# A change to a kernel

A Trainium2 kernel in Tile for eight cores. Each change is traced through the code before it is run; then its result is given, and at the end why.

## The inputs

From the reference program:

~~~python
kernel_name = 'mk_macaron_d1_jaxref_r4_16e6c2'
_drawn_inputs = setup_float32
def setup_float32(seed: int=0):
    np.random.seed(seed)
    _w = jnp.asarray
    def _L0_attn_setup():
        import jax, jax.numpy as jnp
        import numpy as np
        B, T, C = (4, 1024, 256)
        H = 16
        LS = 64
        EPS = 1e-06
        def rmsnorm(x, w):
            xf = x.astype(jnp.float32)
            y = xf * jax.lax.rsqrt(jnp.mean(xf * xf, axis=-1, keepdims=True) + EPS)
            return y.astype(x.dtype) * w
        key = jax.random.key(0)
        k1, k2, k3 = jax.random.split(key, 3)
        x = jax.random.normal(k1, (B, T, C), dtype=jnp.float32)
        w_qkv = jax.random.normal(k2, (C, 3 * C), dtype=jnp.float32) * (1.0 / np.sqrt(C))
        ln_w = jnp.ones((C,), dtype=jnp.float32)
        w_proj = jax.random.normal(k3, (C, C), dtype=jnp.float32) * (1.0 / np.sqrt(C))
        return {'x': x, 'w_qkv': w_qkv, 'ln_w': ln_w, 'w_proj': w_proj}
    _L0_attn_in = _L0_attn_setup()
    def _L0_ffn_setup():
        import jax, jax.numpy as jnp
        import numpy as np
        B, S, H = (4, 512, 256)
        E, K = (8, 2)
        I_R, I_S = (4 * H, 8 * H)
        CAP_FACTOR = 1.25
        SCALE = 1.0
        key = jax.random.key(0)
        ks = jax.random.split(key, 9)
        std = 0.02
        return {'x': jax.random.normal(ks[0], (B, S, H), jnp.float32), 'router_w': std * jax.random.normal(ks[1], (E, H), jnp.float32), 'rg': std * jax.random.normal(ks[2], (E, H, I_R), jnp.float32), 'ru': std * jax.random.normal(ks[3], (E, H, I_R), jnp.float32), 'rd': std * jax.random.normal(ks[4], (E, I_R, H), jnp.float32), 'sg': std * jax.random.normal(ks[5], (H, I_S), jnp.float32), 'su': std * jax.random.normal(ks[6], (H, I_S), jnp.float32), 'sd': std * jax.random.normal(ks[7], (I_S, H), jnp.float32)}
    _L0_ffn_in = _L0_ffn_setup()
    _d = {'L0_attn_x': _L0_attn_in['x'], 'L0_attn_w_qkv': _L0_attn_in['w_qkv'], 'L0_attn_ln_w': _L0_attn_in['ln_w'], 'L0_attn_w_proj': _L0_attn_in['w_proj'], 'L0_ffn_router_w': _L0_ffn_in['router_w'], 'L0_ffn_rg': _L0_ffn_in['rg'], 'L0_ffn_ru': _L0_ffn_in['ru'], 'L0_ffn_rd': _L0_ffn_in['rd'], 'L0_ffn_sg': _L0_ffn_in['sg'], 'L0_ffn_su': _L0_ffn_in['su'], 'L0_ffn_sd': _L0_ffn_in['sd']}
    _x0 = _d['L0_attn_x']
    _d['L0_attn_x'] = jax.random.normal(jax.random.fold_in(jax.random.key(0), 1), (2, 2048, 256), dtype=_x0.dtype)
    del _x0
    return _d
def setup_float32(seed=0):
    import zlib
    import numpy as np
    out = dict(_drawn_inputs(seed))
    spreads = {'L0_attn_ln_w': (1.0, 0.2)}
    factors = {'L0_ffn_router_w': 3.758, 'L0_ffn_rg': 3.293, 'L0_ffn_ru': 3.254, 'L0_ffn_rd': 3.248}
    for name, (base, spread) in spreads.items():
        noise = np.random.default_rng([zlib.crc32(name.encode()), seed]).standard_normal(out[name].shape)
        drawn = base * np.exp(spread * noise) if base else spread * noise
        out[name] = jnp.asarray(drawn.astype(out[name].dtype))
    for name, factor in factors.items():
        out[name] = (out[name] * factor).astype(out[name].dtype)
    return out
def setup_inputs():
    return {k: jnp.asarray(v).astype(jnp.bfloat16) for k, v in setup_float32(0).items()}
~~~

## The kernel

This version passes the check below.

~~~python
from contextlib import nullcontext
import numpy as np
import ml_dtypes
import concourse.bass as bass
from concourse import mybir
from concourse.replica_groups import get_cc_xor_peer_info
F32 = mybir.dt.float32
BF = mybir.dt.bfloat16
FH = mybir.dt.float16
I32 = mybir.dt.int32
U32 = mybir.dt.uint32
ALU = mybir.AluOpType
ACTF = mybir.ActivationFunctionType
AX = mybir.AxisListType.X
GROUPS = [list(range(8))]
CORE = ("core_a", "core_b", "hbm")
EPS_LN = 1e-5
EPS_ATT = 1e-6
EPS_MOE = float(np.finfo(np.float32).eps)
NEG = -1e30
def input_shard_spec():
    return {
        "L0_attn_x": ("core_a", ("core_b", "hbm"), None),
        "L0_ffn_rg": (CORE, None, None),
        "L0_ffn_ru": (CORE, None, None),
        "L0_ffn_rd": (CORE, None, None),
    }
def _constants():
    p = np.arange(128)
    e8 = np.arange(8)
    ident = np.eye(128, dtype=np.float32)
    tri2 = (p[:, None] <= p[None, :]).astype(np.float32) - 1.0 - 4096.0 * ident
    ones = np.ones((128, 128), np.float32)
    osel = np.zeros((128, 32), np.float32)
    for t in range(4):
        for e in range(8):
            osel[t * 8 + e, e * 4 + t] = 1.0
    before = np.zeros((128, 15, 4, 8), np.float32)
    for t1 in range(4):
        for e in range(8):
            for r in range(15):
                for t in range(4):
                    if 4 * (r - 7) + t1 < t:
                        before[t1 * 8 + e, r, t, e] = 1.0
    cb = np.concatenate([ident, tri2, ones, osel, before.reshape(128, 480)], axis=1).astype(ml_dtypes.bfloat16)
    q = p % 64
    causal1 = np.where(np.arange(64)[None, :] <= q[:, None], 0.0, NEG)
    causal = np.tile(causal1, (1, 8))
    basel = np.zeros((128, 8, 2, 64), np.float32)
    for k in range(64):
        basel[k, :, :, k] = 1.0
    for a in range(8):
        for h2 in range(2):
            basel[64 + 2 * a + h2, a, h2, :] = 1.0
            basel[80 + 2 * a + h2, a, h2, :] = 1.0
    caust = np.zeros((128, 128), np.float32)
    caust[0:64, :] = np.where(np.arange(64)[:, None] <= (np.arange(128) % 64)[None, :], 0.0, NEG)
    ca = np.concatenate([causal, basel.reshape(128, 1024), np.tile(caust, (1, 4))], axis=1).astype(
        ml_dtypes.bfloat16
    )
    hm = (p[:, None] // 16 == np.arange(8)[None, :]).astype(np.float32)
    hmask = np.repeat(hm, 64, axis=1)
    iota0 = np.broadcast_to(p[None, :].astype(np.float32), (128, 128))
    rowid = 32.0 * p[:, None] + np.arange(32)[None, :] - 2048.0
    ch = np.concatenate([ident, iota0, rowid, hmask], axis=1).astype(np.float16)
    scan = np.ones((32,), np.float32)
    scan[0] = 0.0
    ebase = np.tile(640.0 * e8, 4)
    cf = np.concatenate(
        [
            np.broadcast_to(scan[None, :], (128, 32)),
            np.broadcast_to(np.arange(5.0)[None, :], (128, 5)),
            np.broadcast_to(ebase[None, :], (128, 32)),
            np.broadcast_to(e8[None, :].astype(np.float32), (128, 8)),
            np.full((128, 8), -0.5),
            np.ones((128, 128)),
        ],
        axis=1,
    ).astype(np.float32)
    return [np.ascontiguousarray(a) for a in (cb, ca, ch, cf)]
def kernel(tc, ins, outs):
    nc = tc.nc
    x_in = ins["L0_attn_x"]
    out = outs[0]
    cb_np, ca_np, ch_np, cf_np = _constants()
    cb_d = nc.inline_tensor(cb_np, name="const_bf")
    ca_d = nc.inline_tensor(ca_np, name="const_at")
    ch_d = nc.inline_tensor(ch_np, name="const_h")
    cf_d = nc.inline_tensor(cf_np, name="const_f")
    with (
        tc.sbuf_pool(name="const", bufs=1) as cp,
        tc.sbuf_pool(name="wts", bufs=1) as wp,
        tc.sbuf_pool(name="per", bufs=1) as pp,
        tc.sbuf_pool(name="work", bufs=2) as wk,
        tc.psum_pool(name="ps", bufs=2) as ps,
    ):
        pid = nc.vector.partition_id()
        xb = pp.tile([128, 4, 256], BF, name="xb")
        xv = x_in[0].rearrange("(t p) c -> p t c", p=128)
        nc.sync.dma_start(out=xb[:, 0:2], in_=xv[:, 0:2])
        nc.sync.dma_start(out=xb[:, 2:4], in_=xv[:, 2:4])
        cb = cp.tile([128, cb_np.shape[1]], BF, name="cb")
        nc.scalar.dma_start(out=cb[:], in_=cb_d[:, :])
        cf = cp.tile([128, cf_np.shape[1]], F32, name="cf")
        nc.scalar.dma_start(out=cf[:], in_=cf_d[:, :])
        ch = cp.tile([128, ch_np.shape[1]], FH, name="ch")
        nc.scalar.dma_start(out=ch[:], in_=ch_d[:, :])
        ident = cb[:, 0:128]
        tri2 = cb[:, 128:256]
        ones = cb[:, 256:384]
        oselc = cb[0:32, 384:416]
        beforec = cb[0:32, 416:896]
        identh = ch[:, 0:128]
        iota0 = ch[:, 128:256]
        rowid = ch[:, 256:288]
        hmaskc = ch[:, 288:800]
        scanm = cf[:, 0:32]
        iota5 = cf[:, 32:37]
        ebase = cf[:, 37:69]
        iota8 = cf[:, 69:77]
        mhalf = cf[:, 77:85]
        onesf = cf[:, 85:213]
        rw = cp.tile([8, 256], BF, name="rw")
        nc.sync.dma_start(out=rw[:], in_=ins["L0_ffn_router_w"][:, :])
        lnw = cp.tile([128, 2], BF, name="lnw")
        nc.scalar.dma_start(out=lnw[:], in_=ins["L0_attn_ln_w"].rearrange("(k p) -> p k", p=128))
        w_sg = wp.tile([128, 2, 2048], BF, name="w_sg")
        w_su = wp.tile([128, 2, 2048], BF, name="w_su")
        w_sd = wp.tile([128, 16, 256], BF, name="w_sd")
        w_rg = wp.tile([128, 2, 1024], BF, name="w_rg")
        w_ru = wp.tile([128, 2, 1024], BF, name="w_ru")
        w_rd = wp.tile([128, 8, 256], BF, name="w_rd")
        w_qkv = wp.tile([128, 2, 768], BF, name="w_qkv")
        w_pr = wp.tile([128, 2, 256], BF, name="w_pr")
        ca = cp.tile([128, ca_np.shape[1]], BF, name="ca")
        causal = ca[:, 0:512]
        basel = ca[0:96, 512:1536].rearrange("p (a c) -> p a c", a=8)
        baser = ca[:, 1536:2048].rearrange("p (t c) -> p t c", t=4)
        sg_v = ins["L0_ffn_sg"].rearrange("(k p) i -> p k i", p=128)
        su_v = ins["L0_ffn_su"].rearrange("(k p) i -> p k i", p=128)
        for c in range(4):
            s = slice(c * 512, (c + 1) * 512)
            nc.sync.dma_start(out=w_sg[:, :, s], in_=sg_v[:, :, s])
            nc.sync.dma_start(out=w_su[:, :, s], in_=su_v[:, :, s])
        def hold(w, src):
            nc.gpsimd.tensor_copy(w[(slice(0, 1), 0, slice(0, 1))], src)
        def load_routed(src):
            for w, n in ((w_rg, "rg"), (w_ru, "ru"), (w_rd, "rd")):
                hold(w, src)
                nc.sync.dma_start(out=w[:], in_=ins["L0_ffn_" + n][0].rearrange("(k p) i -> p k i", p=128))
        def load_rest(src):
            hold(w_sd, src)
            nc.sync.dma_start(out=w_sd[:], in_=ins["L0_ffn_sd"].rearrange("(k p) i -> p k i", p=128))
            hold(w_qkv, src)
            nc.sync.dma_start(out=w_qkv[:], in_=ins["L0_attn_w_qkv"].rearrange("(k p) i -> p k i", p=128))
            hold(w_pr, src)
            nc.sync.dma_start(out=w_pr[:], in_=ins["L0_attn_w_proj"].rearrange("(k p) i -> p k i", p=128))
            nc.gpsimd.tensor_copy(ca[0:1, 0:1], src)
            nc.sync.dma_start(out=ca[:], in_=ca_d[:, :])
        scr = cp.tile([128, 1], F32, name="scr")
        zeros = cp.tile([128, 512], BF, name="zeros")
        nc.vector.memset(zeros[:], 0.0)
        def warm(n):
            wps = ps.tile([128, 512], F32, name="wps", tag="gu", bufs=6)
            for _ in range(n):
                nc.tensor.matmul(wps[:], zeros[:, 0:128], zeros[:], start=True, stop=True)
        nc.scalar.activation(scr[:], zeros[:, 0:1], ACTF.Silu)
        rwT = cp.tile([128, 2, 8], BF, name="rwT")
        rsum = cp.tile([128, 8], F32, name="rsum")
        osel = cp.tile([32, 4], BF, name="osel")
        before = cp.tile([32, 8, 32], BF, name="before")
        def router_setup():
            tp = ps.tile([128, 2, 8], BF, name="tp", tag="tp")
            for k in range(2):
                nc.tensor.transpose(tp[:, k, :], rw[:, k * 128 : (k + 1) * 128], ident[0:8, 0:8])
            nc.vector.tensor_copy(rwT[:], tp[:])
            rsp = ps.tile([128, 8], F32, name="rsp", tag="tp")
            for k in range(2):
                nc.tensor.matmul(rsp[:], ones, rwT[:, k, :], start=k == 0, stop=k == 1)
            nc.vector.tensor_copy(rsum[:], rsp[:])
        def core_setup():
            nc.vector.tensor_copy(osel[:], oselc[:, bass.ds(pid * 4, 4)])
            nc.vector.tensor_copy(
                before[:].rearrange("p c x -> p (c x)"), beforec[:, bass.ds((7 - pid) * 32, 256)]
            )
        iotaw = cp.tile([128, 128, 8], FH, name="iotaw")
        hmask = cp.tile([128, 2, 8, 64], FH, name="hmask")
        lnq = cp.tile([128, 2], F32, name="lnq")
        vbd = pp.tile([128, 4, 2, 8, 2, 17], FH, name="vbd")
        every = pp.tile([128, 4, 8, 256], BF, name="every")
        def late_setup():
            nc.vector.tensor_copy(iotaw[:], iota0.unsqueeze(2).broadcast_to((128, 128, 8)))
            with tc.issue_after(pows[-1].ins):
                nc.gpsimd.memset(vbd[:], 0.0)
                nc.gpsimd.memset(vbd[0:64, :, :, :, 0, 16:17], 1.0)
                nc.gpsimd.memset(vbd[64:128, :, :, :, 1, 16:17], 1.0)
            nc.gpsimd.memset(every[:], 0.0)
            nc.vector.tensor_tensor(lnq[:], lnw[:], lnw[:], ALU.mult)
            nc.vector.tensor_scalar(lnq[:], lnq[:], 0.25, None, ALU.mult)
            for k in range(2):
                nc.vector.tensor_scalar(
                    hmask[:, k].rearrange("p h c -> p (h c)"), hmaskc, lnq[:, k : k + 1], None, ALU.mult
                )
        pows = []
        pows_at = {}
        applied = {}
        pow_qk = {}
        last_v = {}
        def powm(out_ap, in_ap, n):
            with tc.high_priority():
                pows.append(nc.gpsimd.tensor_tensor(out_ap, in_ap, mhalf[:, 0:n], ALU.pow))
        def ln_stats(xt, mv, tiles):
            for t in tiles:
                st = wk.tile([128, 6], F32, name="st", tag="st", bufs=4)
                nc.vector.bn_stats(st[:], xt[:, t, :])
                nc.vector.bn_aggr(mv[:, t, :], st[:])
        def ln_rstd(mv, rstd, t0, n):
            ve = wk.tile([128, n], F32, name="ve", tag="ve%d" % n, bufs=4)
            nc.vector.tensor_scalar(ve[:], mv[:, t0 : t0 + n, 1], EPS_LN, None, ALU.add)
            powm(rstd[:, t0 : t0 + n], ve[:], n)
        def ln_apply(xt, xln, mv, rstd, t, eng):
            return eng.tensor_scalar(
                xln, xt[:, t, :], mv[:, t, 0:1], rstd[:, t : t + 1], ALU.subtract, ALU.mult
            )
        def transposed(xln, xlnT, t):
            tp = ps.tile([128, 2, 128], FH, name="tp", tag="tp")
            for k in range(2):
                nc.tensor.transpose(tp[:, k, :], xln[:, t, k * 128 : (k + 1) * 128], identh)
            nc.scalar.copy(xlnT[:, :, t * 128 : (t + 1) * 128], tp[:])
        def glu(w_g, w_u, k_it, rhsT, n, hT):
            for it in range(k_it):
                s = slice(it * 128, (it + 1) * 128)
                gu = ps.tile([128, 2, 256], F32, name="gu", tag="gu", bufs=6)
                for w, o in ((w_g, gu[:, 0, :n]), (w_u, gu[:, 1, :n])):
                    for k in range(2):
                        nc.tensor.matmul(o, w[:, k, s], rhsT[:, k, :n], start=k == 0, stop=k == 1)
                a = wk.tile([128, 512], F32, name="a", tag="silu", bufs=4)
                nc.scalar.activation(a[:, :n], gu[:, 0, :n], ACTF.Silu)
                nc.vector.tensor_tensor(hT[:, it, :n], gu[:, 1, :n], a[:, :n], ALU.mult)
        def ffn(layer, xt, xln, xlnT, mv, rstd, xraw=None, front=None, down_first=0):
            L = str(layer)
            rows = nc.dram_tensor("rows" + L, (128, 8, 1024), FH)
            eo = nc.dram_tensor("eo" + L, (8, 128, 1280), BF)
            b48 = (128, 4, 8)
            b248 = (128, 2, 4, 8)
            lg = wk.tile([128, 4, 8], F32, name="lg")
            mx = pp.tile([128, 4, 8], F32, name="mx", tag="mx")
            is01 = pp.tile([128, 2, 4, 8], F32, name="is01", tag="is01")
            selT = pp.tile([32, 128], BF, name="selT", tag="selT")
            selA = pp.tile([32, 8, 128], BF, name="selA", tag="selA")
            hS = pp.tile([128, 16, 512], BF, name="hS", tag="hS")
            xg = wk.tile([128, 5, 256], FH, name="xg")
            idx = wk.tile([128, 2, 4], I32, name="idx")
            wv = wk.tile([128, 2, 4], F32, name="wv")
            d = {}
            def router_logits():
                lp = ps.tile([128, 4, 8], F32, name="lp", tag="tp")
                for t in range(4):
                    ts = slice(t * 128, (t + 1) * 128)
                    for k in range(2):
                        src = xlnT if xraw is None else xraw
                        nc.tensor.matmul(lp[:, t, :], src[:, k, ts], rwT[:, k, :], start=k == 0, stop=k == 1)
                d["lp"] = lp
            def router_offset():
                mw = wk.tile([128, 4, 8], F32, name="mw")
                nc.vector.tensor_tensor(
                    mw[:], mv[:, :, 0:1].broadcast_to(b48), rsum[:].unsqueeze(1).broadcast_to(b48), ALU.mult
                )
                d["mw"] = mw
            def router_top2():
                if xraw is None:
                    nc.vector.tensor_copy(lg[:], d["lp"][:])
                else:
                    nc.vector.tensor_tensor(lg[:], d["lp"][:], d["mw"][:], ALU.subtract)
                mi = wk.tile([128, 4, 8], U32, name="mi")
                for t in range(4):
                    nc.vector.max(mx[:, t, :], lg[:, t, :])
                for t in range(4):
                    nc.vector.max_index(mi[:, t, :], mx[:, t, :], lg[:, t, :])
                nc.vector.tensor_tensor(
                    is01[:],
                    iota8.unsqueeze(1).unsqueeze(2).broadcast_to(b248),
                    mi[:, :, 0:2].rearrange("p t s -> p s t").unsqueeze(3).broadcast_to(b248),
                    ALU.is_equal,
                )
                sel = wk.tile([128, 4, 8], BF, name="sel")
                d["sel"] = sel
                nc.vector.tensor_tensor(sel[:], is01[:, 0], is01[:, 1], ALU.add)
            def selection_transposed():
                sel = d["sel"]
                sT = ps.tile([32, 128], F32, name="sT", tag="tp")
                nc.tensor.matmul(sT[:], sel[:].rearrange("p t e -> p (t e)"), ident, start=True, stop=True)
                nc.vector.tensor_copy(selT[:], sT[:])
            def send():
                with tc.collective(
                    replica_groups=GROUPS, shared_outs=[selA[:], rows[:, :, :]], sems=2, stream="sel"
                ) as cc:
                    inc = cc.remote_dma_broadcast_einops(
                        selA[:], selT[:], remote_sem=cc.sems[0], repeat="R p f -> S p R f"
                    )
                    inc2 = cc.remote_dma_broadcast_einops(
                        rows[:, :, :],
                        xln[:].rearrange("p t c -> p (t c)"),
                        remote_sem=cc.sems[1],
                        repeat="R p f -> S p R f",
                    )
                    cc.wait_inc(cc.sems[0], inc, acquire=[selA[:]])
                    cc.wait_inc(cc.sems[1], inc2, acquire=[rows[:, :, :]])
                if layer == 0:
                    load_routed(selA[0:1, 7, 0:1])
            def own_column():
                op = ps.tile([128, 8, 4], F32, name="op", tag="tp")
                for c in range(8):
                    nc.tensor.matmul(op[:, c, :], selA[:, c, :], osel[:], start=True, stop=True)
                own = wk.tile([128, 32], BF, name="own")
                nc.vector.tensor_copy(own[:], op[:].rearrange("p c t -> p (c t)"))
                d["own"] = own
            def own_places():
                own = d["own"]
                pp2 = ps.tile([128, 2, 32], F32, name="pp2", tag="tp")
                nc.tensor.matmul(pp2[:, 0, :], ones, own[:], start=True, stop=True)
                nc.tensor.matmul(pp2[:, 1, :], tri2, own[:], start=True, stop=True)
                scn = wk.tile([128, 32], F32, name="scn")
                nc.vector.tensor_tensor_scan(scn[:], scanm, pp2[:, 0, :], 0.0, ALU.mult, ALU.add)
                val = wk.tile([128, 32], I32, name="val")
                nc.vector.scalar_tensor_tensor(val[:], scn[:], 4095.0, pp2[:, 1, :], ALU.add, ALU.add)
                lo_i = wk.tile([128, 32], I32, name="lo_i")
                nc.vector.tensor_scalar(lo_i[:], val[:], 127, None, ALU.bitwise_and)
                hi = wk.tile([128, 32], I32, name="hi")
                nc.vector.tensor_scalar(hi[:], val[:], 7, None, ALU.arith_shift_right)
                lo = wk.tile([128, 32], FH, name="lo")
                nc.vector.tensor_copy(lo[:], lo_i[:])
                hoh = wk.tile([128, 5, 32], FH, name="hoh")
                b532 = (128, 5, 32)
                nc.vector.tensor_tensor(
                    hoh[:],
                    hi[:].unsqueeze(1).broadcast_to(b532),
                    iota5.unsqueeze(2).broadcast_to(b532),
                    ALU.is_equal,
                )
                rh = wk.tile([128, 5, 32], FH, name="rh")
                nc.vector.tensor_tensor(rh[:], hoh[:], rowid.unsqueeze(1).broadcast_to(b532), ALU.mult)
                d["lo"], d["rh"] = lo, rh
                d["lp2"] = ps.tile([128, 5], F32, name="lp2", tag="tp")
            def one_hot(jb):
                oh = wk.tile([128, 128, 8], FH, name="oh", tag="oh", bufs=4)
                nc.vector.tensor_tensor(
                    oh[:],
                    iotaw[:],
                    d["lo"][:, jb * 8 : jb * 8 + 8].unsqueeze(1).broadcast_to((128, 128, 8)),
                    ALU.is_equal,
                )
                d["oh", jb] = oh
            def place(jb):
                for j in range(8 * jb, 8 * jb + 8):
                    nc.tensor.matmul(
                        d["lp2"][:], d["oh", jb][:, :, j % 8], d["rh"][:, :, j], start=j == 0, stop=j == 31
                    )
            def fetch():
                lst = wk.tile([128, 5], I32, name="lst")
                nc.vector.tensor_scalar(lst[:], d["lp2"][:], 2048.0, None, ALU.add)
                rows_v = rows[:, :, :].rearrange("p c (t f) -> (p c t) f", t=4)
                for i in range(5):
                    nc.gpsimd.indirect_dma_start(
                        out=xg[:, i, :],
                        out_offset=None,
                        in_=rows_v,
                        in_offset=bass.IndirectOffsetOnAxis(ap=lst[:, i : i + 1], axis=0),
                    )
                if layer == 0:
                    load_rest(xg[0:1, 4, 0:1])
            ua = {}
            def pe(it, c0=0, n=512):
                s = slice(it * 128, (it + 1) * 128)
                if n == 256:
                    gu = ps.tile([128, 2, 256], F32, name="gu", tag="gu", bufs=6)
                    g, u = gu[:, 0, :], gu[:, 1, :]
                else:
                    g = ps.tile([128, 512], F32, name="g", tag="gu", bufs=6)[:]
                    u = ps.tile([128, 512], F32, name="u", tag="gu", bufs=6)[:]
                for w, o in ((w_sg, g), (w_su, u)):
                    for k in range(2):
                        nc.tensor.matmul(o, w[:, k, s], xlnT[:, k, c0 : c0 + n], start=k == 0, stop=k == 1)
                a = wk.tile([128, 512], F32, name="a", tag="silu", bufs=4)
                nc.scalar.activation(a[:, :n], g, ACTF.Silu)
                ua[it, c0] = (u, a)
            def mul(it, c0=0, n=512):
                u, a = ua.pop((it, c0))
                nc.vector.scalar_tensor_tensor(hS[:, it, c0 : c0 + n], u, 0.5, a[:, :n], ALU.mult, ALU.mult)
            def token_scale():
                ms = wk.tile([128, 4], F32, name="ms")
                nc.vector.tensor_tensor(ms[:], rstd[:], rstd[:], ALU.mult)
                nc.vector.tensor_tensor(ms[:], ms[:], mv[:, :, 1], ALU.mult)
                nc.vector.tensor_scalar(ms[:], ms[:], EPS_MOE, None, ALU.add)
                r2 = wk.tile([128, 4], F32, name="r2")
                powm(r2[:], ms[:], 4)
                d["r2"] = r2
            def combine_weights():
                r2 = d["r2"]
                if xraw is not None:
                    nc.vector.tensor_tensor(r2[:], r2[:], rstd[:], ALU.mult)
                dd = wk.tile([128, 4], F32, name="dd")
                nc.vector.tensor_tensor(dd[:], mx[:, :, 0], mx[:, :, 1], ALU.subtract)
                nc.vector.tensor_tensor(dd[:], dd[:], r2[:], ALU.mult)
                th = wk.tile([128, 4], F32, name="th")
                nc.scalar.activation(th[:], dd[:], ACTF.Tanh, scale=0.5)
                hw = wk.tile([128, 2, 4], F32, name="hw")
                d["th"], d["hw"] = th, hw
            def carry():
                cap = ps.tile([32, 128], F32, name="cap", tag="tp")
                for c in range(8):
                    nc.tensor.matmul(cap[:], before[:, c, :], selA[:, c, :], start=c == 0, stop=c == 7)
                d["cap"] = cap
            def token_places():
                th, hw = d["th"], d["hw"]
                nc.vector.tensor_scalar(hw[:, 0], th[:], 0.25, 0.25, ALU.mult, ALU.add)
                nc.vector.tensor_scalar(hw[:, 1], th[:], -0.25, 0.25, ALU.mult, ALU.add)
                car = wk.tile([32, 1], F32, name="car")
                nc.vector.tensor_reduce(car[:], d["cap"][:], AX, ALU.add)
                posT = wk.tile([32, 128], F32, name="posT")
                nc.vector.tensor_tensor_scan(posT[:], onesf[0:32, :], selT[:], car[:], ALU.mult, ALU.add)
                posh = wk.tile([32, 128], FH, name="posh")
                nc.vector.tensor_scalar(posh[:], posT[:], -1.0, 1000.0, ALU.add, ALU.min)
                d["posh"] = posh
            def token_index():
                pt2 = ps.tile([128, 32], FH, name="pt2", tag="tp")
                nc.tensor.transpose(pt2[:], d["posh"][:], identh[0:32, 0:32])
                po = wk.tile([128, 32], I32, name="po")
                nc.vector.tensor_copy(po[:], pt2[:])
                hio = wk.tile([128, 32], I32, name="hio")
                nc.vector.tensor_scalar(hio[:], po[:], 7, None, ALU.arith_shift_right)
                va = wk.tile([128, 4, 8], F32, name="va")
                nc.vector.tensor_scalar(va[:].rearrange("p t e -> p (t e)"), po[:], 640.0, None, ALU.is_lt)
                r1 = wk.tile([128, 32], F32, name="r1")
                nc.vector.scalar_tensor_tensor(r1[:], hio[:], -639.0, ebase, ALU.mult, ALU.add)
                va2 = wk.tile([128, 2, 4, 8], F32, name="va2")
                nc.vector.tensor_tensor(va2[:], is01[:], va[:].unsqueeze(1).broadcast_to(b248), ALU.mult)
                ro = wk.tile([128, 4, 8], F32, name="ro")
                nc.vector.scalar_tensor_tensor(
                    ro[:].rearrange("p t e -> p (t e)"), po[:], 5.0, r1[:], ALU.mult, ALU.add
                )
                vs = wk.tile([128, 2, 4], F32, name="vs")
                nc.vector.tensor_reduce(vs[:], va2[:], AX, ALU.add)
                rr = wk.tile([128, 2, 4, 8], F32, name="rr")
                nc.vector.tensor_tensor(rr[:], va2[:], ro[:].unsqueeze(1).broadcast_to(b248), ALU.mult)
                nc.vector.tensor_tensor(wv[:], d["hw"][:], vs[:], ALU.mult)
                idxf = wk.tile([128, 2, 4], F32, name="idxf")
                nc.vector.tensor_reduce(idxf[:], rr[:], AX, ALU.add)
                nc.vector.tensor_copy(idx[:], idxf[:])
            ordered = tc.manual_schedule(engines={mybir.EngineType.PE, mybir.EngineType.DVE})
            with ordered:
                if layer == 0:
                    start, normalise, transpose = front
                    start()
                    router_offset()
                    router_logits()
                    warm(3)
                    normalise()
                    router_top2()
                    transpose()
                    selection_transposed()
                    send()
                    core_setup()
                    pe(0)
                    late_setup()
                    pe(1)
                    token_scale()
                    mul(0)
                    own_column()
                    pe(2)
                    mul(1)
                    own_places()
                    pe(3)
                    one_hot(0)
                    one_hot(1)
                    mul(2)
                    pe(4)
                    place(0)
                    place(1)
                    one_hot(2)
                    one_hot(3)
                    mul(3)
                    pe(5)
                    place(2)
                    place(3)
                    mul(4)
                    fetch()
                    for it in range(6, 16):
                        pe(it)
                        mul(it - 1)
                        if it == 8:
                            carry()
                        if it == 9:
                            combine_weights()
                        if it == 10:
                            token_places()
                    mul(15)
                else:
                    half = [(it, 0, 256) for it in range(16)] + [(it, 256, 256) for it in range(16)]
                    done = [0, 0]
                    def ahead(n, lag=3):
                        for _ in range(n):
                            pe(*half[done[0]])
                            done[0] += 1
                            behind(lag)
                    def behind(lag):
                        while done[1] < done[0] - lag:
                            mul(*half[done[1]])
                            done[1] += 1
                    ahead(6)
                    router_logits()
                    ahead(2)
                    router_top2()
                    ahead(2, 4)
                    selection_transposed()
                    send()
                    token_scale()
                    ahead(4)
                    own_column()
                    behind(2)
                    ahead(1)
                    own_places()
                    ahead(1)
                    one_hot(0)
                    one_hot(1)
                    ahead(2)
                    place(0)
                    place(1)
                    one_hot(2)
                    one_hot(3)
                    ahead(2)
                    place(2)
                    place(3)
                    behind(2)
                    fetch()
                    ahead(4, 2)
                    carry()
                    combine_weights()
                    ahead(2, 2)
                    token_places()
                    ahead(6, 1)
                    behind(0)
            acc = {}
            def down(t):
                dp = ps.tile([128, 256], F32, name="dp", tag="gu", bufs=6)
                acc[t] = dp
                if xraw is not None:
                    nc.tensor.matmul(dp[:], ident, xt[:, t, :], start=True, stop=False)
                for k in range(16):
                    nc.tensor.matmul(
                        dp[:],
                        hS[:, k, t * 128 : (t + 1) * 128],
                        w_sd[:, k, :],
                        start=k == 0 and xraw is None,
                        stop=False,
                    )
            for t in range(down_first):
                down(t)
            token_index()
            wdiag = pp.tile([128, 4, 2, 128], FH, name="wdiag", tag="wdiag")
            for t in range(4):
                for i in range(2):
                    nc.gpsimd.tensor_scalar(wdiag[:, t, i, :], identh, wv[:, i, t : t + 1], None, ALU.mult)
            eos = pp.tile([128, 5, 256], BF, name="eos", tag="eos")
            chunks = ((0, 2), (2, 2), (4, 1))
            with tc.collective(
                replica_groups=GROUPS, shared_outs=[eo[:, :, :]], sems=len(chunks), stream="eo"
            ) as cc:
                for ch_, (i0, ni) in enumerate(chunks):
                    n = ni * 128
                    xgT = wk.tile([128, 2, 256], FH, name="xgT", tag="xgT")
                    tp = ps.tile([128, 2, 256], FH, name="tp", tag="tp")
                    for i in range(ni):
                        for k in range(2):
                            nc.tensor.transpose(
                                tp[:, k, i * 128 : (i + 1) * 128],
                                xg[:, i0 + i, k * 128 : (k + 1) * 128],
                                identh,
                            )
                    nc.scalar.copy(xgT[:, :, :n], tp[:, :, :n])
                    hR = wk.tile([128, 8, 256], BF, name="hR", tag="hR")
                    glu(w_rg, w_ru, 8, xgT, n, hR)
                    for i in range(ni):
                        ep = ps.tile([128, 256], F32, name="ep", tag="gu", bufs=6)
                        for k in range(8):
                            nc.tensor.matmul(
                                ep[:], hR[:, k, i * 128 : (i + 1) * 128], w_rd[:, k, :], start=k == 0, stop=k == 7
                            )
                        nc.scalar.copy(eos[:, i0 + i, :], ep[:])
                    fs = slice(i0 * 256, (i0 + ni) * 256)
                    inc = cc.remote_dma_broadcast_einops(
                        eo[:, :, fs],
                        eos[:, i0 : i0 + ni, :].rearrange("p i f -> p (i f)"),
                        remote_sem=cc.sems[ch_],
                        repeat="R p f -> S R p f",
                    )
                    cc.wait_inc(cc.sems[ch_], inc, acquire=[eo[:, :, fs]])
            eo_v = eo[:, :, :].rearrange("e p (i f) -> (e p i) f", f=256)
            def gather(t):
                yg = wk.tile([128, 2, 256], BF, name="yg", tag="yg", bufs=4)
                for i in range(2):
                    nc.gpsimd.indirect_dma_start(
                        out=yg[:, i, :],
                        out_offset=None,
                        in_=eo_v,
                        in_offset=bass.IndirectOffsetOnAxis(ap=idx[:, i, t : t + 1], axis=0),
                    )
                return yg
            def combine(t, yg):
                for i in range(2):
                    nc.tensor.matmul(acc[t][:], wdiag[:, t, i, :], yg[:, i, :], start=False, stop=i == 1)
                return acc[t]
            return gather, combine, down
        def attention(t, xp, xt, xnew, mv, rstd):
            xl = wk.tile([128, 1, 256], FH, name="xl", bufs=4)
            st = wk.tile([128, 6], F32, name="st", tag="st", bufs=4)
            with tc.issue_after(applied[t - 1].ins) if t >= 2 else nullcontext():
                nc.vector.bn_stats(st[:], xp[:])
            nc.vector.bn_aggr(mv[:, t, :], st[:])
            nc.scalar.copy(xt[:, t, :], xp[:])
            if t == 0:
                nc.scalar.activation(scr[:], mv[:, t, 0:1], ACTF.Exp, scale=0.0)
            ln_rstd(mv, rstd, t, 1)
            pows_at[t] = pows[-1]
            yield
            applied[t] = ln_apply(xt, xl[:, 0, :], mv, rstd, t, nc.vector)
            tp = ps.tile([128, 2, 128], FH, name="tp", tag="tp")
            for k in range(2):
                nc.tensor.transpose(tp[:, k, :], xl[:, 0, k * 128 : (k + 1) * 128], identh)
            xT = wk.tile([128, 2, 256], FH, name="xT", bufs=4)
            nc.scalar.copy(
                xT[:].rearrange("p k (g r c) -> p (k g) r c", g=2, r=2),
                tp[:].rearrange("p k (g c) -> p (k g) c", g=2).unsqueeze(2).broadcast_to((128, 4, 2, 64)),
            )
            yield
            qk = ps.tile([128, 512], F32, name="qk", tag="gu", bufs=6)
            for k in range(2):
                nc.tensor.matmul(qk[:], xT[:, k, 64:192], w_qkv[:, k, 0:512], start=k == 0, stop=k == 1)
            ssq = wk.tile([128, 2], F32, name="ssq", bufs=4)
            sqj = wk.tile([128, 256], BF, name="sqj", bufs=4)
            for i in range(2):
                nc.scalar.activation(
                    sqj[:], qk[:, i * 256 : (i + 1) * 256], ACTF.Square, accum_out=ssq[:, i : i + 1]
                )
            rqk = wk.tile([128, 2], F32, name="rqk", bufs=4)
            nc.vector.tensor_scalar(ssq[:], ssq[:], 1.0 / 256, EPS_ATT, ALU.mult, ALU.add)
            powm(rqk[:], ssq[:], 2)
            pow_qk[t] = pows[-1]
            vp = ps.tile([128, 2, 256], F32, name="vp", tag="gu", bufs=6)
            for g in range(2):
                for k in range(2):
                    last_v[t] = nc.tensor.matmul(
                        vp[:, g, :],
                        xT[:, k, g * 128 : (g + 1) * 128],
                        w_qkv[:, k, 512:768],
                        start=k == 0,
                        stop=k == 1,
                    )
            if t == 0:
                warm(2)
            vb = t
            vv = vp[:].rearrange("p g (a h d) -> p (g a) h d", h=2, d=16)
            for hp in range(2):
                r = slice(64 * hp, 64 * hp + 64)
                nc.scalar.copy(
                    vbd[r, vb, :, :, hp, 0:16].rearrange("p g a d -> p (g a) d"), vv[r, :, hp, :]
                )
            yield
            qkn = wk.tile([128, 512], FH, name="qkn", bufs=3)
            nc.vector.tensor_scalar(qkn[:, 0:256], qk[:, 0:256], rqk[:, 0:1], None, ALU.mult)
            nc.scalar.activation(qkn[:, 256:512], qk[:, 256:512], ACTF.Copy, scale=rqk[:, 1:2])
            tq = ps.tile([128, 4, 128], FH, name="tq", tag="tp")
            for i in range(4):
                nc.tensor.transpose(tq[:, i, :], qkn[:, i * 128 : (i + 1) * 128], identh)
            qkT = wk.tile([128, 4, 128], FH, name="qkT", bufs=4)
            nc.scalar.copy(qkT[:], tq[:])
            yield
            kbd = wk.tile([128, 2, 2, 8, 64], FH, name="kbd", bufs=3)
            for k, gs, eng in ((0, slice(0, 2), nc.vector), (1, slice(0, 2), nc.vector)):
                shape = (128, gs.stop - gs.start, 8, 64)
                eng.tensor_tensor(
                    kbd[:, k, gs],
                    qkT[:, 2 + k, :].rearrange("p (g c) -> p g c", g=2)[:, gs].unsqueeze(2).broadcast_to(shape),
                    hmask[:, k].unsqueeze(1).broadcast_to(shape),
                    ALU.mult,
                )
            nm = wk.tile([128, 16], F32, name="nm", bufs=4)
            for k in range(2):
                S = ps.tile([128, 512], F32, name="S", tag="gu", bufs=6)
                nc.tensor.matmul(S[:], ident, causal, start=True, stop=False, skip_group_check=True)
                for g in range(2):
                    nc.tensor.matmul(
                        S[64 * g : 64 * g + 64, :],
                        qkT[:, k, 64 * g : 64 * g + 64],
                        kbd[:, k, g].rearrange("p h c -> p (h c)"),
                        start=False,
                        stop=True,
                        skip_group_check=True,
                    )
                nc.vector.tensor_reduce(
                    nm[:, 8 * k : 8 * k + 8], S[:].rearrange("p (h c) -> p h c", c=64), AX, ALU.max, negate=True
                )
            yield
            nmb = wk.tile([128, 2, 16], BF, name="nmb", bufs=4)
            nc.vector.tensor_copy(nmb[:, 0, :], nm[:])
            nc.vector.tensor_tensor(nmb[:, 1, :], nm[:], nmb[:, 0, :], ALU.subtract)
            nt = ps.tile([128, 128], F32, name="nt", tag="tp")
            nc.tensor.matmul(
                nt[64:96, :], nmb[:].rearrange("p a h -> p (a h)"), ident, start=True, stop=True
            )
            nc.scalar.copy(baser[64:96, t, :], nt[64:96, :])
            PT = wk.tile([128, 8, 128], FH, name="PT", bufs=3)
            for k in range(2):
                ST = ps.tile([128, 4, 128], F32, name="ST", tag="gu", bufs=6)
                for a in range(4):
                    for g in range(2):
                        nc.tensor.matmul(
                            ST[:, a, 64 * g : 64 * g + 64],
                            kbd[:, k, g, 2 * a : 2 * a + 2, :].rearrange("p h c -> p (h c)"),
                            qkT[:, k, 64 * g : 64 * g + 64],
                            start=a == 0 and g == 0,
                            stop=False,
                            skip_group_check=True,
                        )
                for a in range(4):
                    nc.tensor.matmul(
                        ST[:, a, :], basel[:, 4 * k + a, :], baser[0:96, t, :], start=False, stop=True,
                        skip_group_check=True,
                    )
                nc.scalar.activation(PT[:, 4 * k : 4 * k + 4, :], ST[:], ACTF.Exp)
            yield
            if t == 3:
                nc.scalar.activation(scr[:], PT[:, 0, 0:1], ACTF.Silu)
                warm(2)
            yp = ps.tile([128, 8, 34], F32, name="yp", tag="gu", bufs=6)
            for a in range(8):
                for g in range(2):
                    nc.tensor.matmul(
                        yp[64 * g : 64 * g + 64, a, :],
                        PT[:, a, 64 * g : 64 * g + 64],
                        vbd[:, vb, g, a].rearrange("p h d -> p (h d)"),
                        start=True,
                        stop=True,
                    )
            ypv = yp[:].rearrange("p a (h d) -> p (a h) d", h=2)
            rec = wk.tile([128, 16], F32, name="rec", bufs=4)
            nc.vector.reciprocal(rec[:], ypv[:, :, 16])
            y = wk.tile([128, 16, 16], FH, name="y", bufs=4)
            nc.vector.tensor_tensor(
                y[:], ypv[:, :, 0:16], rec[:].unsqueeze(2).broadcast_to((128, 16, 16)), ALU.mult
            )
            yield
            if t >= 2:
                warm(2)
            ty = ps.tile([128, 2, 128], FH, name="ty", tag="tp")
            yf = y[:].rearrange("p h d -> p (h d)")
            for k in range(2):
                nc.tensor.transpose(ty[:, k, :], yf[:, k * 128 : (k + 1) * 128], identh)
            yT = wk.tile([128, 2, 128], FH, name="yT", bufs=4)
            nc.scalar.copy(yT[:], ty[:])
            op = ps.tile([128, 256], F32, name="op", tag="gu", bufs=6)
            for k in range(2):
                nc.tensor.matmul(op[:], yT[:, k, :], w_pr[:, k, :], start=k == 0, stop=k == 1)
            nc.vector.tensor_tensor(xnew[:, t, :], op[:], xt[:, t, :], ALU.add)
            yield
        def pipeline(gens, skew):
            live = [True] * len(gens)
            step = 0
            while any(live):
                for i, g in enumerate(gens):
                    if live[i] and step >= i * skew:
                        try:
                            next(g)
                        except StopIteration:
                            live[i] = False
                step += 1
        x1 = pp.tile([128, 4, 256], F32, name="x1")
        x2 = pp.tile([128, 4, 256], F32, name="x2")
        x3 = pp.tile([128, 4, 256], BF, name="x3")
        xln = [pp.tile([128, 4, 256], FH, name="xln%d" % i) for i in range(2)]
        xlnT = [pp.tile([128, 2, 512], FH, name="xlnT%d" % i) for i in range(2)]
        mv = [pp.tile([128, 4, 2], F32, name="mv%d" % i) for i in range(3)]
        rstd = [pp.tile([128, 4], F32, name="rstd%d" % i) for i in range(3)]
        xraw = pp.tile([128, 2, 512], BF, name="xraw")
        def start():
            warm(5)
            for h in range(2):
                ln_stats(xb, mv[0], range(2 * h, 2 * h + 2))
                ln_rstd(mv[0], rstd[0], 2 * h, 2)
            for t in range(4):
                tp = ps.tile([128, 2, 128], BF, name="tp", tag="tp")
                for k in range(2):
                    nc.tensor.transpose(tp[:, k, :], xb[:, t, k * 128 : (k + 1) * 128], ident)
                nc.scalar.copy(xraw[:, :, t * 128 : (t + 1) * 128], tp[:])
                if t % 2 == 1:
                    warm(3)
            router_setup()
            warm(3)
        def normalise0():
            for t in range(4):
                ln_apply(xb, xln[0][:, t, :], mv[0], rstd[0], t, nc.vector)
        def transposed0():
            for t in range(4):
                transposed(xln[0], xlnT[0], t)
        gather0, combine0, down0 = ffn(0, xb, xln[0], xlnT[0], mv[0], rstd[0], xraw, (start, normalise0, transposed0))
        x1p = {}
        yg0 = {t: gather0(t) for t in range(2)}
        with tc.manual_schedule(engines={mybir.EngineType.PE}):
            for t in range(3):
                down0(t)
            x1p[0] = combine0(0, yg0[0])
            down0(3)
            x1p[1] = combine0(1, yg0[1])
        def middle(t):
            if t >= 2:
                with tc.issue_after(pows_at[t - 2].ins), tc.issue_after(last_v[t - 2].ins):
                    x1p[t] = combine0(t, gather0(t))
            xp = x1p[t]
            yield from attention(t, xp, x1, x2, mv[1], rstd[1])
            ln_stats(x2, mv[2], [t])
            ln_rstd(mv[2], rstd[2], t, 1)
            yield
            ln_apply(x2, xln[1][:, t, :], mv[2], rstd[2], t, nc.vector)
            transposed(xln[1], xlnT[1], t)
        pipeline([middle(t) for t in range(4)], 1)
        gather1, combine1, down1 = ffn(1, x2, xln[1], xlnT[1], mv[2], rstd[2], down_first=2)
        ov = out.rearrange("b s c -> (b s) c").rearrange("(r t p) c -> p t r c", r=8, p=128)
        with tc.collective(replica_groups=GROUPS, shared_outs=[every[:]], sems=4, stream="out") as cc:
            ygs = [gather1(t) for t in range(4)]
            for t in range(4):
                if t >= 2:
                    down1(t)
                xp = combine1(t, ygs[t])
                nc.vector.tensor_tensor(x3[:, t, :], xp[:], x2[:, t, :], ALU.add)
            for arm in tc.SwitchCoreId([mybir.EngineType.Pool], n=256):
                rank = arm.logical % 8
                peer = get_cc_xor_peer_info(arm.logical, rank, node_id_4=arm.node_id_4)
                for t in range(4):
                    cc.remote_dma(
                        every[:, t, rank, :],
                        x3[:, t, :],
                        remote_sem=cc.sems[t],
                        pid=peer.peer_pid,
                        routing_id=peer.peer_routing_id,
                        dma_engine_mask=peer.peer_dma_mask,
                    )
                if rank == 0:
                    total = 0
                    for r in range(8):
                        src = get_cc_xor_peer_info(arm.logical + r, r, node_id_4=arm.node_id_4)
                        total += src.peer_dma_mask.bit_count()
                    for t in range(4):
                        cc.wait_inc(cc.sems[t], total, acquire=[every[:, t]])
            for t in range(4):
                nc.sync.dma_start(out=ov[:, t], in_=every[:, t])
~~~

## The check

Each version is built for the chip and then run in the instruction-level simulator with its race detector on. The run must end, and the outputs must be finite and agree with the reference within bounds. A version can fail by a data race, a semaphore race, a deadlock, NaN or inf, wrong values, a read of memory that it has not written, or a refusal by the build. The simulator fills memory that was never written with NaN and refuses most reads of bytes that still belong to an earlier tile. Tile gives a tile its slot at its first write; tiles of one tag take their slots in the order in which the code first writes them, while other ready work may be reordered; a deadlock over slots is found when the kernel is built.

## Change 1, to the kernel above

~~~diff
--- before.py
+++ after.py
@@ -194,7 +194,6 @@
                 nc.gpsimd.memset(vbd[:], 0.0)
                 nc.gpsimd.memset(vbd[0:64, :, :, :, 0, 16:17], 1.0)
                 nc.gpsimd.memset(vbd[64:128, :, :, :, 1, 16:17], 1.0)
-            nc.gpsimd.memset(every[:], 0.0)
             nc.vector.tensor_tensor(lnq[:], lnw[:], lnw[:], ALU.mult)
             nc.vector.tensor_scalar(lnq[:], lnq[:], 0.25, None, ALU.mult)
             for k in range(2):
~~~

### Trace

1. The diff has one hunk, inside `late_setup()`. It deletes `nc.gpsimd.memset(every[:], 0.0)`. The tile touched is `every = pp.tile([128, 4, 8, 256], BF, name="every")`, in pool `per` with `bufs=1` and its own tag. No PSUM bank, semaphore, index or shape is altered.

2. Space: 4 × 8 × 256 × 2 = 16384 bytes per partition, before and after. The tile is still declared and still used by the last collective, so nothing grows.

3. Queue neighbours of the removed line. Before it on Pool stand the three `vbd` memsets under `tc.issue_after(pows[-1].ins)`; after it in `late_setup` come only vector instructions. Does anything else wait on this memset? `every` appears again only in the last collective: `shared_outs=[every[:]]`, the `cc.remote_dma` calls, `acquire=[every[:, t]]`, and the final DMA. The `vbd` memsets and the `powm` calls touch other bytes. No other consumer loses an ordering edge.

4. Could core 0 lose its guard against early remote writes? The collective names `every[:]` in `shared_outs`, as the first one names `selA[:]`, an SBUF tile with no local write before its collective. With the memset gone there is one local writer fewer for the remote writes to meet. How the slot is bound for a shared output is not printed, but the tag is private, so no earlier tile has those bytes by name. No new race shows here.

5. Who writes `every` on each core now? The arm computes `rank = arm.logical % 8` and `peer = get_cc_xor_peer_info(arm.logical, rank, node_id_4=arm.node_id_4)`. The name and arguments give an XOR peer. First trip, logical 0: rank 0, peer 0 ^ 0 = 0. Middle trip, logical 3: rank 3, peer 3 ^ 3 = 0. Last of the group, logical 7: peer 7 ^ 7 = 0. For logical 8 to 15 the same rule gives 8. Every sender therefore targets the rank 0 core of its group, at `every[:, t, rank, :]`.

6. Core 0: are all its bytes covered? For each t from 0 to 3, the eight senders fill ranks 0 to 7, each with 256 columns over 128 partitions. That is the full `[128, 4, 8, 256]`. Under `if rank == 0:` the mask bits of all eight sources are summed into `total`, and `cc.wait_inc(cc.sems[t], total, acquire=[every[:, t]])` precedes the read. On core 0 the memset was redundant, since every zero is overwritten before being read.

7. Cores 1 to 7: the arm sends and then skips the `if rank == 0:` block. No sender has them as peer, so no remote byte lands in their own `every`. The loop `nc.sync.dma_start(out=ov[:, t], in_=every[:, t])` stands outside both the arm loop and the `if`, so it executes on all eight cores.

8. Does any other line fill those bytes on cores 1 to 7? A search of the printed code for `every` as an output finds the declaration, the deleted memset, and the `cc.remote_dma` destination. The destination names the tile locally, but the data goes to `peer.peer_pid`, which is core 0. So nothing remains. At t = 0 on core 1 the DMA reads `every[:, 0]`, 2048 elements per partition, all unwritten; the same holds at t = 3. Before the change these were zeros, which made the read legal.

9. Can that be harmless because those cores' outputs are not the compared ones? The passing kernel writes zeros there, which cannot equal the reference, so the value comparison evidently rests on core 0's copy. That closes the wrong-value question for cores 1 to 7, but not the read itself: never-written bytes hold NaN in the simulator and are read by the DMA. The check lists a read of unwritten memory as a failure in its own right.

10. Weighing: core 0 stays complete and ordered, and no deadlock or semaphore change appears. The fault is on the seven other cores, certain on every schedule: the final DMA reads an `every` that nobody wrote. It can be reported as the unwritten read or as the NaN it carries; the read comes first. The remaining doubt is whether the simulator inspects a plain DMA on cores whose output is not compared. The forecast is a failure by a read of never-written memory.

Verdict before the run: it reads memory that it has not written, or goes out of bounds (chance of passing: 14 in 100).

### Result

The version read memory that it had not written, or went out of bounds.

~~~text
concourse.bass_interp.WorkerFailure: Worker process crashed during simulation: 2 (exit code 1), 3 (exit code 1), 4 (exit code 1), 5 (exit code 1), 6 (exit code 1), 8 (exit code 1)
Worker 2 raised RuntimeError: Attempt to read data for sbuf tensor every_153 (id: 31) accessed memory that's uninitialized
(The other workers' errors are in this exception's `raised`, and on stderr.)
~~~

## Why change 1 failed

Another version passed the same check. Against the failing version:

~~~diff
--- before.py
+++ after.py
@@ -235,7 +235,8 @@
                         nc.tensor.matmul(o, w[:, k, s], rhsT[:, k, :n], start=k == 0, stop=k == 1)
                 a = wk.tile([128, 512], F32, name="a", tag="silu", bufs=4)
                 nc.scalar.activation(a[:, :n], gu[:, 0, :n], ACTF.Silu)
-                nc.vector.tensor_tensor(hT[:, it, :n], gu[:, 1, :n], a[:, :n], ALU.mult)
+                last = nc.vector.tensor_tensor(hT[:, it, :n], gu[:, 1, :n], a[:, :n], ALU.mult)
+            return last
         def ffn(layer, xt, xln, xlnT, mv, rstd, xraw=None, front=None, down_first=0):
             L = str(layer)
             rows = nc.dram_tensor("rows" + L, (128, 8, 1024), FH)
@@ -578,7 +579,7 @@
                             )
                     nc.scalar.copy(xgT[:, :, :n], tp[:, :, :n])
                     hR = wk.tile([128, 8, 256], BF, name="hR", tag="hR")
-                    glu(w_rg, w_ru, 8, xgT, n, hR)
+                    last = glu(w_rg, w_ru, 8, xgT, n, hR)
                     for i in range(ni):
                         ep = ps.tile([128, 256], F32, name="ep", tag="gu", bufs=6)
                         for k in range(8):
@@ -594,6 +595,10 @@
                         repeat="R p f -> S R p f",
                     )
                     cc.wait_inc(cc.sems[ch_], inc, acquire=[eo[:, :, fs]])
+            if layer == 0:
+                with tc.issue_after(last.ins):
+                    for t in range(4):
+                        nc.vector.memset(every[:, t], 0.0)
             eo_v = eo[:, :, :].rearrange("e p (i f) -> (e p i) f", f=256)
             def gather(t):
                 yg = wk.tile([128, 2, 256], BF, name="yg", tag="yg", bufs=4)
@@ -824,11 +829,11 @@
         pipeline([middle(t) for t in range(4)], 1)
         gather1, combine1, down1 = ffn(1, x2, xln[1], xlnT[1], mv[2], rstd[2], down_first=2)
         ov = out.rearrange("b s c -> (b s) c").rearrange("(r t p) c -> p t r c", r=8, p=128)
+        for t in range(2, 4):
+            down1(t)
         with tc.collective(replica_groups=GROUPS, shared_outs=[every[:]], sems=4, stream="out") as cc:
             ygs = [gather1(t) for t in range(4)]
             for t in range(4):
-                if t >= 2:
-                    down1(t)
                 xp = combine1(t, ygs[t])
                 nc.vector.tensor_tensor(x3[:, t, :], xp[:], x2[:, t, :], ALU.add)
             for arm in tc.SwitchCoreId([mybir.EngineType.Pool], n=256):
~~~

The deleted `nc.gpsimd.memset(every[:], 0.0)` was the sole local write of `every`. In the arms each sender takes `rank = arm.logical % 8` and pushes its block to the peer at XOR distance `rank`, which is the rank 0 core of its group (3 ^ 3 = 0, 7 ^ 7 = 0). So that core receives all eight blocks, and the other seven receive none. Yet `nc.sync.dma_start(out=ov[:, t], in_=every[:, t])` stands outside `if rank == 0:` and runs on every core. On the seven it reads bytes nobody wrote; the message names `every_153` as uninitialized, and this DMA is the sole printed read.

The deciding rule, that unwritten memory must as a rule not be read, comes from the stated check and the message; who writes comes from the code, with the XOR rule taken from the name of `get_cc_xor_peer_info`, whose body is not printed. `cc.wait_inc` could not help: it declares a count and fills no bytes.

Hunk 3 restores the write as four `nc.vector.memset(every[:, t], 0.0)`, covering the whole tile on every core. This is a cure: on the seven cores the outputs are again defined zeros. Hunks 1 and 2 only supply `last`, which places those memsets; hunk 4 moves two `down1` calls ahead of the collective and writes no byte of `every`.

On a chip those cores would likely store leftover SBUF bytes in `out` (not run). Whether that harms depends on how the eight outputs are used, which is not printed.

The trace in hindsight. Step 8 decided it, on the XOR arithmetic of step 5 and the unconditional loop quoted in step 7: no line fills `every` on seven cores, and the store reads it. Step 5 took the XOR peer from the name `get_cc_xor_peer_info`, and the uninitialized read fits it. Step 9 rested on a guess: that the comparison "evidently rests on core 0's copy". Zeros elsewhere would equally suit a sum over cores, and the lines that collect outputs are not printed; the result leaves this open. Step 10's doubt, whether the simulator inspects a plain DMA on such cores, is settled: worker 2 stopped on a read of `every`. The message lists six crashed workers, not seven, and prints the error of worker 2 alone. Step 4 left the slot binding of a shared output unseen.

To carry over. When a memset of a buffer filled by remote writes is removed, list for each core which bytes arrive and compare them with what that core later reads. A store outside the rank test still runs on cores that receive nothing.
